# A change to a kernel

A Trainium2 kernel in raw Bass. Each change is traced through the code before it is run; then its result is given, and at the end why.

## The inputs

From the reference program:

~~~python
kernel_name = 'mk_hybrid_d2_jaxref_r8_187ce4'
~~~

The reference program's inputs, by name, type and shape:

~~~text
L0_attn_a_X: float32 [4, 512, 128]
L0_attn_a_Wq: float32 [128, 1024]
L0_attn_a_Wk: float32 [128, 256]
L0_attn_a_Wv: float32 [128, 256]
L0_attn_a_Wpost: float32 [1024, 128]
L0_attn_b_Wq: float32 [128, 256]
L0_attn_b_Wk: float32 [128, 256]
L0_attn_b_Wv: float32 [128, 128]
L0_attn_b_Wo: float32 [128, 128]
L0_attn_b_lambda_q1: float32 [8]
L0_attn_b_lambda_k1: float32 [8]
L0_attn_b_lambda_q2: float32 [8]
L0_attn_b_lambda_k2: float32 [8]
L0_attn_b_gamma: float32 [128]
L0_attn_b_beta: float32 [128]
L0_ffn_W_r: float32 [128, 128]
L0_ffn_W_k: float32 [128, 128]
L0_ffn_W_v: float32 [128, 128]
L0_ffn_mu_r: float32 [128]
L0_ffn_mu_k: float32 [128]
L1_attn_a_cpe1_w: float32 [128, 1, 3]
L1_attn_a_cpe1_b: float32 [128]
L1_attn_a_norm1_g: float32 [128]
L1_attn_a_norm1_b: float32 [128]
L1_attn_a_in_w: float32 [128, 128]
L1_attn_a_in_b: float32 [128]
L1_attn_a_actp_w: float32 [128, 128]
L1_attn_a_actp_b: float32 [128]
L1_attn_a_dwc_w: float32 [128, 1, 3]
L1_attn_a_dwc_b: float32 [128]
L1_attn_a_qk_w: float32 [128, 256]
L1_attn_a_qk_b: float32 [256]
L1_attn_a_lepe_w: float32 [128, 1, 3]
L1_attn_a_lepe_b: float32 [128]
L1_attn_a_out_w: float32 [128, 128]
L1_attn_a_out_b: float32 [128]
L1_attn_a_cpe2_w: float32 [128, 1, 3]
L1_attn_a_cpe2_b: float32 [128]
L1_attn_a_norm2_g: float32 [128]
L1_attn_a_norm2_b: float32 [128]
L1_attn_a_fc1_w: float32 [128, 512]
L1_attn_a_fc1_b: float32 [512]
L1_attn_a_fc2_w: float32 [512, 128]
L1_attn_a_fc2_b: float32 [128]
L1_attn_b_wq_w: float32 [128, 128]
L1_attn_b_wq_b: float32 [128]
L1_attn_b_wk_w: float32 [128, 128]
L1_attn_b_wk_b: float32 [128]
L1_attn_b_wv_w: float32 [128, 128]
L1_attn_b_wv_b: float32 [128]
L1_attn_b_wo_w: float32 [128, 128]
L1_attn_b_wo_b: float32 [128]
L1_ffn_w_router: float32 [128, 8]
L1_ffn_w_gating: float32 [128, 8]
L1_ffn_w_gate: float32 [8, 128, 512]
L1_ffn_w_up: float32 [8, 128, 512]
L1_ffn_w_down: float32 [8, 512, 128]
~~~

## The kernel

This version passes the check below. Parts that the changes do not touch are left out, as marked.

~~~python
from contextlib import ExitStack
import numpy as np
import concourse.bass as bass
from concourse import mybir
P = 128
C = 128
B = 4
T = 512
N = B * T
NT = N // P
TPC = T // P
HH = 4
D8 = 8
DA = 64
NE = 8
FF = 512
FB = FF // P
UNITS = HH * TPC
SPLIT8 = 3
ROWS8 = SPLIT8 * SPLIT8 * D8
SHIFT8 = 96
NSH = 2 * HH
EPS = 1e-5
F32 = mybir.dt.float32
BF16 = mybir.dt.bfloat16
ALU = mybir.AluOpType
ACT = mybir.ActivationFunctionType
AX = mybir.AxisListType
W_COLS = [
# ... lines 30 to 36 left out
K_COLS = [("ident", 128), ("mean", 128), ("rope", 128), ("ropeT", 128), ("block", 128), ("pick", 6)]
V_COLS = [
# ... lines 39 to 44 left out
LAMBDA_INIT = 0.8 - 0.6 * float(np.exp(-0.3 * 11))
def offsets(cols):
    at, out = 0, {}
    for name, n in cols:
        out[name] = (at, n)
        at += n
    return out, at
def run_groups(eng, ng, body, head=2, tail=2):
    loops = (ng - head - tail) // 3
    for g in range(head):
        body(g, g % 3, g // 3)
    with eng.Fori(0, loops) as t:
        for q in range(head, head + 3):
            body(3 * t + q, q % 3, t + q // 3)
    for g in range(3 * loops + head, ng):
        body(g, g % 3, g // 3)
def build(nc, x_in, wts, cst, vec, moe_w, stack_const, ident_bf, out):
    wofs, wn = offsets(W_COLS)
    kofs, kn = offsets(K_COLS)
    with ExitStack() as ctx:
        def sb(name, shape, dt=F32):
            return ctx.enter_context(nc.sbuf_tensor(name, shape, dt))
        sems = {}
        def sem(name):
            if name not in sems:
                sems[name] = ctx.enter_context(nc.semaphore(name))
            return sems[name]
        def dram(name, shape, dt):
            return nc.dram_tensor(name, shape, dt, kind="Internal").ap()
# ... lines 74 to 84 left out
        pbuf = sb("pbuf", [P, 8, T])
# ... lines 86 to 91 left out
        identb = sb("identb", [P, P], BF16)
        wog = xn[:, 0:6 * P].rearrange("p (m n) -> p m n", m=3)
        osum = sq[:, 0:2 * T].rearrange("p (s t) -> p s t", s=2)
        onorm = std[:, 0:2 * T].rearrange("p (s t) -> p s t", s=2)
        maskrow = sq[:, N // 2:N].bitcast(BF16)
        mx = sb("mx", [P, UNITS])
        shift = sb("shift", [P, TPC, 2, HH], BF16)
# ... lines 99 to 101 left out
        rsum = sb("rsum", [P, UNITS])
        ps = ctx.enter_context(nc.psum_tensor("ps", [P, 8, T], F32))
        def w(name, a=0, n=None):
            o, full = wofs[name]
            return wsb[:, o + a:o + a + (full - a if n is None else n)]
        def k(name):
            o, n = kofs[name]
            return ksb[:, o:o + n]
        def v(name):
            i = V_COLS.index(name)
            return vsb[:, i:i + 1]
        def ch(t, c):
            return t[:, c * T:(c + 1) * T]
        def bf_view(at, n):
            return arena[:, at:at + n // 2].bitcast(BF16)
        st_a = [bf_view(1024 * i, 2048).rearrange("p (h t) -> p h t", h=HH) for i in range(3)]
        st_b = [bf_view(3072 + 1024 * i, 2048).rearrange("p (h t) -> p h t", h=HH) for i in range(3)]
        st_c = [bf_view(6144 + 1024 * i, 2048).rearrange("p (h t) -> p h t", h=HH) for i in range(3)]
        ka = [bf_view(9216 + 256 * i, 512) for i in range(3)]
        va = [arena[:, 9984 + 768 * i:9984 + 768 * (i + 1)].rearrange("p (k n) -> p k n", k=TPC) for i in range(3)]
        vn = [arena[:, 9984 + 512 * i:9984 + 512 * (i + 1)].rearrange("p (k h n) -> p k h n", k=TPC, h=HH)
              for i in range(3)]
# ... lines 124 to 132 left out
        score = [ps[:, i, :] for i in range(2)]
        tscore = [ps[:, 2 + i, :] for i in range(2)]
        o_bank = [ps[:, 4 + i, :] for i in range(2)]
        sh_bank, pr_bank = ps[:, 6, :], ps[:, 7, :]
        block = ctx.enter_context(nc.Block())
        dchain = [0]
        def link(dve, ins):
            dchain[0] += 1
            ins.then_inc(sem("dve_chain"), 1)
            dve.wait_ge(sem("dve_chain"), dchain[0])
        def stage_end(eng, s):
            eng.drain().then_inc(sem("stage_done"), 1)
            eng.wait_ge(sem("stage_done"), 5 * s)
        def ln_pe(pe, i, src, src_ready=None):
# ... lines 147 to 156 left out
            for c in range(B):
# ... lines 158 to 162 left out
                last.then_inc(sem("ln_bc"), 1)
        def ln_act(act, i, dst):
            for c in range(B):
                act.wait_ge(sem("ln_cent"), B * i + c + 1)
                nc.scalar.activation(ch(sq, c), ch(dst, c), ACT.Square).then_inc(sem("ln_sq"), 1)
            for c in range(B):
                act.wait_ge(sem("ln_var"), B * i + c + 1)
                nc.scalar.activation(dev[:, TPC * c:TPC * (c + 1)], bankB[c][:, 0:TPC], ACT.Sqrt, bias=v("eps")) \
                    .then_inc(sem("ln_std"), 1)
        def ln_dve(dve, i, src, dst, g=None, b=None):
            for c in range(B):
                dve.wait_ge(sem("ln_mean"), B * i + c + 1)
                nc.vector.tensor_tensor(ch(dst, c), ch(src, c), bankA[c], ALU.subtract).then_inc(sem("ln_cent"), 1)
            for c in range(B):
                dve.wait_ge(sem("ln_std"), B * i + c + 1)
                nc.vector.reciprocal(rdev[:, TPC * c:TPC * (c + 1)], dev[:, TPC * c:TPC * (c + 1)]) \
                    .then_inc(sem("ln_rec"), 1)
            for c in range(B):
# ... lines 181 to 185 left out
                last.then_inc(sem("ln_out"), 1)
        def conv_dve(dve, dst, src, c, center, left, right, bias):
            d, s = ch(dst, c), ch(src, c)
            link(dve, nc.vector.tensor_scalar(d, s, v(center), v(bias), ALU.mult, ALU.add))
# ... lines 190 to 212 left out
        NQA, NKA = 8, 2
        NPA = NQA + NKA
# ... lines 215 to 282 left out
        NGA = 16
        def aload(sp, g, m):
# ... lines 285 to 288 left out
            sp.dma_start(st_c[m][0:DA], a_k[bass.ds(g, 1), 0].rearrange("g d t -> d g t")
                         .broadcast_to([DA, HH, T])).then_inc(s, 16)
            sp.dma_start(va[m][:, :, DA:2 * DA], a_v[bass.ds(g, 1)].rearrange("g p k d -> (g p) k d")).then_inc(s, 16)
        def a_sp(sp):
            for m in range(3):
# ... lines 294 to 297 left out
            def body(g, m, o):
                if isinstance(g, int) and g + 2 >= NGA:
                    return
                if not (isinstance(g, int) and g == 0):
                    sp.wait_ge(sem("a_av"), UNITS * g)
                aload(sp, g + 2, (m + 2) % 3)
            run_groups(sp, NGA, body)
            sp.wait_ge(sem("a_sel"), 48)
        def a_pe(pe):
            def pass1(m, u, slot):
                h, i = u // TPC, u % TPC
                q = slice(i * P, (i + 1) * P)
                nc.tensor.matmul(score[slot], st_a[m][:, h, q], ka[m], start=True, stop=False)
                nc.tensor.matmul(score[slot], st_b[m][0:DA, h, q], st_c[m][0:DA, h, :], start=False,
                                 stop=True).then_inc(sem("a_s"), 1)
            def values(g, m, u, first):
                h, i = u // TPC, u % TPC
                pe.wait_ge(sem("a_exp"), UNITS * g + u + 1)
                if i == 0 and not (first and h < 2):
                    pe.wait_ge(sem("a_oset"), HH * g + h - 1)
                o = DA if h % 2 == 0 else 0
                nc.tensor.matmul(o_bank[h % 2], va[m][:, i, o:o + P], pbuf[:, u % 4, :], start=(i == 0),
                                 stop=(i == TPC - 1)).then_inc(sem("a_av"), 1)
            def turn_sums(g, pair):
                pe.wait_ge(sem("a_oset"), HH * g + 2 * pair + 2)
                for i in range(TPC):
                    for j in range(2):
                        last = nc.tensor.matmul(sh_bank[:, 2 * i + j:2 * i + j + 1], osum[:, j, i * P:(i + 1) * P],
                                                k("pick")[:, HH + j:HH + j + 1], start=True, stop=True)
                last.then_inc(sem("a_sums"), 1)
            def spread(g, pair):
                pe.wait_ge(sem("a_rec"), 2 * g + pair + 1)
                for i in range(TPC):
                    for j in range(2):
                        last = nc.tensor.matmul(sh_bank[DA * j:DA * j + DA, i * P:(i + 1) * P],
                                                rsum[:, 2 * i + j:2 * i + j + 1].broadcast_to([P, DA]), k("ident"),
                                                start=True, stop=True)
                last.then_inc(sem("a_spread"), 1)
            def project(g, m, pair, first):
                if pair == 0:
                    pe.wait_ge(sem("a_wset"), g + 1)
                    if not first:
                        pe.wait_ge(sem("a_add"), g)
                pe.wait_ge(sem("a_norm"), HH * g + 2 * pair + 2)
                nc.tensor.matmul(pr_bank, wog[:, m, pair * P:(pair + 1) * P], onorm[:, pair, :],
                                 start=(pair == 0), stop=(pair == 1)).then_inc(sem("a_pr"), 1)
            def turn_shift(g):
                pe.wait_ge(sem("a_shift"), g + 1)
                for i in range(TPC):
                    last = nc.tensor.matmul(sh_bank[0:NSH, i * P:(i + 1) * P], shift[:, i, :, :], identb[:, :],
                                            start=True, stop=True)
                last.then_inc(sem("a_turn"), 1)
            pe.wait_ge(sem("a_got0"), 80)
            for u in range(UNITS):
                if u >= 2:
                    pe.wait_ge(sem("a_max"), u - 1)
                pass1(0, u, u % 2)
            turn_shift(0)
            def body(g, m, o):
                first = isinstance(g, int) and g == 0
                last = isinstance(g, int) and g == NGA - 1
                m1 = (m + 1) % 3
                if first:
                    pe.wait_ge(sem("a_sel"), 48)
                    pe.wait_ge(sem("a_ones"), 1)
                if not last:
                    pe.wait_ge(sem(f"a_got{m1}"), 80 * (o + (m + 1) // 3 + 1))
                for u in range(UNITS):
                    h, i = u // TPC, u % TPC
                    if not last:
                        pe.wait_ge(sem("a_max"), UNITS * (g + 1) + u - 1)
                        pass1(m1, u, u % 2)
                    if i == 0:
                        pe.wait_ge(sem("a_shset"), HH * g + h + 1)
                    if not (first and u < 2):
                        pe.wait_ge(sem("a_exp"), UNITS * g + u - 1)
                    q = slice(i * P, (i + 1) * P)
                    nc.tensor.matmul(tscore[u % 2], ka[m][:, q], st_a[m][:, h, :], start=True, stop=False)
                    nc.tensor.matmul(tscore[u % 2], st_c[m][0:DA + NSH, h, q], st_b[m][0:DA + NSH, h, :],
                                     start=False, stop=True).then_inc(sem("a_t"), 1)
                    if u >= 1:
                        values(g, m, u - 1, first)
                    if not first and u == 1:
                        pe.wait_ge(sem("a_shset"), HH * g + HH)
                        turn_sums(g - 1, 1)
                    if not first and u == 3:
                        spread(g - 1, 1)
                    if not first and u == 5:
                        project(g - 1, (m + 2) % 3, 1, first)
                    if u == 10:
                        if first:
                            pe.wait_ge(sem("a_shset"), HH)
                        turn_sums(g, 0)
                    if u == 12:
                        spread(g, 0)
                    if u == 14:
                        project(g, m, 0, first)
                if not last:
                    turn_shift(g + 1)
                values(g, m, UNITS - 1, first)
            run_groups(pe, NGA, body)
            turn_sums(NGA - 1, 1)
            spread(NGA - 1, 1)
            project(NGA - 1, (NGA - 1) % 3, 1, False)
        def a_act(act):
            def shifts(g, m):
                act.wait_ge(sem("a_turn"), g + 1)
                for h in range(HH):
                    nc.scalar.activation(st_b[m][DA:DA + NSH, h, :], sh_bank[0:NSH, :], ACT.Copy) \
                        .then_inc(sem("a_shset"), 1)
            shifts(0, 0)
            def body(g, m, o):
                first = isinstance(g, int) and g == 0
                last = isinstance(g, int) and g == NGA - 1
                def copy_out(h):
                    act.wait_ge(sem("a_av"), UNITS * g + TPC * h + TPC)
                    if not (first and h < 2):
                        act.wait_ge(sem("a_norm"), HH * g + h - 1)
                    nc.scalar.activation(osum[:, h % 2, :], o_bank[h % 2], ACT.Copy).then_inc(sem("a_oset"), 1)
                for u in range(UNITS):
                    act.wait_ge(sem("a_t"), UNITS * g + u + 1)
                    if not (first and u < 4):
                        act.wait_ge(sem("a_av"), UNITS * g + u - 3)
                    nc.scalar.activation(pbuf[:, u % 4, :], tscore[u % 2], ACT.Exp, scale=DA ** -0.5) \
                        .then_inc(sem("a_exp"), 1)
                    if u % TPC == 1 and u > TPC:
                        copy_out(u // TPC - 1)
                if not last:
                    shifts(g + 1, (m + 1) % 3)
                copy_out(HH - 1)
            run_groups(act, NGA, body)
        def a_dve(dve):
            def row_max(n, u):
                dve.wait_ge(sem("a_s"), n)
                h, i = u // TPC, u % TPC
                nc.vector.reduce_max(mx[:, i * HH + h:i * HH + h + 1], score[u % 2], AX.X).then_inc(sem("a_max"), 1)
            def negate(n, g):
                dve.wait_ge(sem("a_max"), n)
                m3 = mx[:, :].rearrange("p (i h) -> p i h", i=TPC)
                nc.vector.tensor_scalar(shift[:, :, 0, :], m3, -1.0, None, ALU.mult).then_inc(sem("a_shift_hi"), 1)
                dve.wait_ge(sem("a_shift_hi"), g + 1)
                nc.vector.scalar_tensor_tensor(shift[:, :, 1, :], m3, -1.0, shift[:, :, 0, :], ALU.mult,
                                               ALU.subtract).then_inc(sem("a_shift"), 1)
            def add(g):
                dve.wait_ge(sem("a_pr"), 2 * g + 2)
                at = (g // HH) * T
                nc.vector.tensor_tensor(x[:, bass.ds(at, T)], x[:, bass.ds(at, T)], pr_bank, ALU.add) \
                    .then_inc(sem("a_add"), 1)
            def recip(g, pair):
                dve.wait_ge(sem("a_sums"), 2 * g + pair + 1)
                nc.vector.reciprocal(rsum[:, 0:2 * TPC], sh_bank[:, 0:2 * TPC]).then_inc(sem("a_rec"), 1)
            def norm(g, pair, first):
                dve.wait_ge(sem("a_spread"), 2 * g + pair + 1)
                if not first:
                    dve.wait_ge(sem("a_pr"), 2 * g + pair - 1)
                for j in range(2):
                    r = slice(DA * j, DA * j + DA)
                    nc.vector.tensor_tensor(onorm[r, pair, :], osum[r, j, :], sh_bank[r, :], ALU.mult) \
                        .then_inc(sem("a_norm"), 1)
            for u in range(UNITS):
                row_max(u + 1, u)
            negate(UNITS, 0)
            def body(g, m, o):
                first = isinstance(g, int) and g == 0
                last = isinstance(g, int) and g == NGA - 1
                for u in range(UNITS):
                    if not last:
                        row_max(UNITS * (g + 1) + u + 1, u)
                    if not first and u == 2:
                        recip(g - 1, 1)
                    if not first and u == 3:
                        norm(g - 1, 1, isinstance(g, int) and g == 1)
                    if not first and u == 5:
                        add(g - 1)
                    if u == 11:
                        recip(g, 0)
                    if u == 12:
                        norm(g, 0, first)
                if not last:
                    negate(UNITS * (g + 2), g + 1)
            run_groups(dve, NGA, body)
            recip(NGA - 1, 1)
            norm(NGA - 1, 1, False)
            add(NGA - 1)
# ... lines 482 to 486 left out
            def body(g, m, o):
                if not (isinstance(g, int) and g < 3):
                    pool.wait_ge(sem("a_pr"), 2 * g - 4)
                kv = g % HH
                nc.gpsimd.tensor_copy(wog[:, m, :], wsb[:, bass.ds(kv * (2 * P) + wofs["a_wpost"][0], 2 * P)]) \
                    .then_inc(sem("a_wset"), 1)
            run_groups(pool, NGA, body, 3, 0)
        class Narrow:
# ... lines 495 to 501 left out
            def s(self, name):
                return sem(f"n_{name}")
            def base(self, name):
                if self.before is None:
                    return 0
                e = self.before
                if name[:3] == "got":
                    return 96 * len(range(int(name[3]), e.ng, 3))
                if name[:3] == "put":
                    return 32 * (e.np // 4)
                once = {"mask": 1, "maskput": 16, "rows": 96, "ones": 1, "vproj": NT, "vset": NT}
                if name in once:
                    return once[name]
                if name in ("proj", "full", "rest", "mid", "hi", "lo"):
                    return e.np
                return e.ng * {"s": UNITS, "max": UNITS, "t": UNITS, "exp": UNITS, "shset": HH, "av": TPC}.get(name, 1)
# ... lines 518 to 647 left out
                def body(g, m, o):
                    if isinstance(g, int) and g + 2 >= self.ng:
                        return
                    if not (isinstance(g, int) and g == 0):
                        sp.wait_ge(self.s("t"), self.base("t") + UNITS * g)
                    self.load(sp, g + 2, (m + 2) % 3)
                run_groups(sp, self.ng, body)
            def main_pe(self, pe):
                def pass1(m, u):
                    i, h = u // HH, u % HH
                    nc.tensor.matmul(score[u % 2], st_a[m][0:ROWS8 + 2, h, i * P:(i + 1) * P],
                                     st_c[m][0:ROWS8 + 2, h, :], start=True, stop=True).then_inc(self.s("s"), 1)
                def values(g, m, i, first):
                    pe.wait_ge(self.s("exp"), self.base("exp") + UNITS * g + HH * (i + 1))
                    if i == 0:
                        pe.wait_ge(self.s("vst"), self.base("vst") + g + 1)
                        if not first:
                            pe.wait_ge(self.s("oset"), self.base("oset") + g)
                    for h in range(HH):
                        last = nc.tensor.matmul(o_bank[0][32 * h:32 * h + 32, :], vn[m][:, i, h, :],
                                                pbuf[:, HH * (i % 2) + h, :], start=(i == 0), stop=(i == TPC - 1))
                    last.then_inc(self.s("av"), 1)
                def turn_sums(g):
                    pe.wait_ge(self.s("oset"), self.base("oset") + g + 1)
                    for i in range(TPC):
                        last = nc.tensor.matmul(o_bank[1][:, HH * i:HH * i + HH], osum[:, 0, i * P:(i + 1) * P],
                                                k("pick")[:, 0:HH], start=True, stop=True)
                    last.then_inc(self.s("sums"), 1)
                def spread(g):
                    pe.wait_ge(self.s("rec"), self.base("rec") + g + 1)
                    for i in range(TPC):
                        for j in range(HH):
                            last = nc.tensor.matmul(o_bank[1][32 * j:32 * j + 32, i * P:(i + 1) * P],
                                                    rsum[:, HH * i + j:HH * i + j + 1].broadcast_to([P, 32]),
                                                    k("ident"), start=True, stop=True)
                    last.then_inc(self.s("spread"), 1)
                def project(g, m, first):
                    pe.wait_ge(self.s("norm"), self.base("norm") + g + 1)
                    if not first:
                        pe.wait_ge(self.s("add"), self.base("add") + g)
                    nc.tensor.matmul(pr_bank, wog[:, m, 0:P], onorm[:, 0, :], start=True, stop=True) \
                        .then_inc(self.s("pr"), 1)
                def turn_shift(g):
                    pe.wait_ge(self.s("shift"), self.base("shift") + g + 1)
                    for i in range(TPC):
                        last = nc.tensor.matmul(sh_bank[0:NSH, i * P:(i + 1) * P], shift[:, i, :, :], identb[:, :],
                                                start=True, stop=True)
                    last.then_inc(self.s("turn"), 1)
                pe.wait_ge(self.s("got0"), self.base("got0") + 96)
                for u in range(UNITS):
                    if u >= 2:
                        pe.wait_ge(self.s("max"), self.base("max") + u - 1)
                    pass1(0, u)
                turn_shift(0)
                def body(g, m, o):
                    first = isinstance(g, int) and g == 0
                    last = isinstance(g, int) and g == self.ng - 1
                    m1 = (m + 1) % 3
                    if not last:
                        pe.wait_ge(self.s(f"got{m1}"), self.base(f"got{m1}") + 96 * (o + (m + 1) // 3 + 1))
                    for u in range(UNITS):
                        i, h = u // HH, u % HH
                        if not last:
                            pe.wait_ge(self.s("max"), self.base("max") + UNITS * (g + 1) + u - 1)
                            pass1(m1, u)
                        if i == 0:
                            pe.wait_ge(self.s("shset"), self.base("shset") + HH * g + h + 1)
                        if not (first and u < 2):
                            pe.wait_ge(self.s("exp"), self.base("exp") + UNITS * g + u - 1)
                        nc.tensor.matmul(tscore[u % 2], st_c[m][0:SHIFT8 + NSH, h, i * P:(i + 1) * P],
                                         st_a[m][0:SHIFT8 + NSH, h, :], start=True, stop=True).then_inc(self.s("t"), 1)
                        if u == 2 and not first:
                            turn_sums(g - 1)
                        if u == 6 and not first:
                            spread(g - 1)
                        if u == 11 and not first:
                            project(g - 1, (m + 2) % 3, isinstance(g, int) and g == 1)
                        if h == 1 and i >= 1:
                            values(g, m, i - 1, first)
                    if not last:
                        turn_shift(g + 1)
                    values(g, m, TPC - 1, first)
                run_groups(pe, self.ng, body)
                turn_sums(self.ng - 1)
                spread(self.ng - 1)
                project(self.ng - 1, (self.ng - 1) % 3, False)
            def main_act(self, act):
                def shifts(g, m):
                    act.wait_ge(self.s("turn"), self.base("turn") + g + 1)
                    for h in range(HH):
                        nc.scalar.activation(st_a[m][SHIFT8:SHIFT8 + NSH, h, :], sh_bank[0:NSH, :], ACT.Copy) \
                            .then_inc(self.s("shset"), 1)
                shifts(0, 0)
                def body(g, m, o):
                    first = isinstance(g, int) and g == 0
                    last = isinstance(g, int) and g == self.ng - 1
                    for u in range(UNITS):
                        act.wait_ge(self.s("t"), self.base("t") + UNITS * g + u + 1)
                        if u % HH == 0 and not (first and u < 2 * HH):
                            act.wait_ge(self.s("av"), self.base("av") + TPC * g + u // HH - 1)
                        nc.scalar.activation(pbuf[:, u % 8, :], tscore[u % 2], ACT.Exp, scale=D8 ** -0.5) \
                            .then_inc(self.s("exp"), 1)
                    if not last:
                        shifts(g + 1, (m + 1) % 3)
                    act.wait_ge(self.s("av"), self.base("av") + TPC * g + TPC)
                    if not first:
                        act.wait_ge(self.s("norm"), self.base("norm") + g)
                    nc.scalar.activation(osum[:, 0, :], o_bank[0], ACT.Copy).then_inc(self.s("oset"), 1)
                run_groups(act, self.ng, body)
            def main_dve(self, dve):
                def row_max(n, u):
                    dve.wait_ge(self.s("s"), self.base("s") + n)
                    nc.vector.reduce_max(mx[:, u:u + 1], score[u % 2], AX.X).then_inc(self.s("max"), 1)
                def negate(n, g):
                    dve.wait_ge(self.s("max"), self.base("max") + n)
                    m3 = mx[:, :].rearrange("p (i h) -> p i h", i=TPC)
                    nc.vector.tensor_scalar(shift[:, :, 0, :], m3, -1.0, None, ALU.mult).then_inc(self.s("shift_hi"), 1)
                    dve.wait_ge(self.s("shift_hi"), self.base("shift_hi") + g + 1)
                    nc.vector.scalar_tensor_tensor(shift[:, :, 1, :], m3, -1.0, shift[:, :, 0, :], ALU.mult,
                                                   ALU.subtract).then_inc(self.s("shift"), 1)
                def recip(g):
                    dve.wait_ge(self.s("sums"), self.base("sums") + g + 1)
                    nc.vector.reciprocal(rsum[:, :], o_bank[1][:, 0:UNITS]).then_inc(self.s("rec"), 1)
                def norm(g, first):
                    dve.wait_ge(self.s("spread"), self.base("spread") + g + 1)
                    if not first:
                        dve.wait_ge(self.s("pr"), self.base("pr") + g)
                    nc.vector.tensor_tensor(onorm[:, 0, :], osum[:, 0, :], o_bank[1], ALU.mult) \
                        .then_inc(self.s("norm"), 1)
                def add(g):
                    dve.wait_ge(self.s("pr"), self.base("pr") + g + 1)
                    at = (g // self.gpb) * T
                    dst = x if self.masked else acc_narrow
                    nc.vector.tensor_tensor(dst[:, bass.ds(at, T)], dst[:, bass.ds(at, T)], pr_bank, ALU.add) \
                        .then_inc(self.s("add"), 1)
                for u in range(UNITS):
                    row_max(u + 1, u)
                negate(UNITS, 0)
                def body(g, m, o):
                    first = isinstance(g, int) and g == 0
                    last = isinstance(g, int) and g == self.ng - 1
                    for u in range(UNITS):
                        if not last:
                            row_max(UNITS * (g + 1) + u + 1, u)
                        if u == 4 and not first:
                            recip(g - 1)
                        if u == 8 and not first:
                            norm(g - 1, isinstance(g, int) and g == 1)
                        if u == 13 and not first:
                            add(g - 1)
                    if not last:
                        negate(UNITS * (g + 2), g + 1)
                run_groups(dve, self.ng, body)
                recip(self.ng - 1)
                norm(self.ng - 1, False)
                add(self.ng - 1)
            def main_pool(self, pool):
                def body(g, m, o):
                    b = g // self.gpb
                    gb = g % self.gpb
                    if not (isinstance(g, int) and g < 3):
                        pool.wait_ge(self.s("pr"), self.base("pr") + g - 2)
                    vt = ub[0]
                    if self.masked:
                        src = vt[:, bass.ds(b * T + gb * (HH * D8), (TPC - 1) * C + HH * D8)]
                        for i in range(TPC):
                            nc.gpsimd.tensor_copy(vn[m][:, i, :, 0:D8],
                                                  src[:, i * C:i * C + HH * D8].rearrange("p (h d) -> p h d", h=HH))
                    else:
                        src = vt[:, bass.ds(b * T + gb * (2 * D8), (TPC - 1) * C + 2 * D8)]
                        for i in range(TPC):
                            for s2 in range(2):
                                nc.gpsimd.tensor_copy(
                                    vn[m][:, i, :, 0:D8].rearrange("p (h s) d -> p h s d", s=2)[:, :, s2, :],
                                    src[:, i * C:i * C + 2 * D8].rearrange("p (h d) -> p h d", h=2))
                    nc.gpsimd.tensor_copy(wog[:, m, 0:P], wsb[:, bass.ds(gb * P + wofs[f"{self.n}_wo"][0], P)]) \
                        .then_inc(self.s("vst"), 1)
# ... lines 825 to 868 left out
        EQ, EK = ub
        KF = pb[0]
        TOK = pb[1]
        KT = [parts_out[:, 2 * j:2 * j + 2, :, :].rearrange("p a b t -> p (a b t)").bitcast(F32)[:, 0:T]
# ... lines 873 to 876 left out
        def sub(t, c):
            return t[:, c * P:(c + 1) * P]
# ... lines 879 to 1033 left out
        NU = NE * FB
# ... lines 1035 to 1110 left out
                def scaled(e):
                    dve.wait_ge(sem("e_w"), cc * NE + e + 1)
                    nc.vector.tensor_tensor(xs[e % 2], xn[:, at], w_bank, ALU.mult).then_inc(sem("e_xs"), 1)
# ... lines 1114 to 1295 left out
def kernel(**inputs):
# ... lines 1297 to 1301 left out
    def narrow(wt, tensors):
        return wt.reshape(C, tensors, 4, HH, D8).transpose(0, 1, 2, 4, 3).reshape(C, -1)
    def narrow_vec(b):
        return b.reshape(4, HH, D8).transpose(0, 2, 1).reshape(-1)
# ... lines 1306 to 1352 left out
    aps = [nc.dram_tensor(n, t.shape, mybir.dt.from_np(t.dtype), kind="ExternalInput").ap() for n, t in arrays.items()]
    out = nc.dram_tensor("out", (B, T, C), F32, kind="ExternalOutput").ap()
    build(nc, *aps, out)
    got = run_bass_kernel_spmd(nc, [arrays], core_ids=[0])
    return got.results[0]["out"]
~~~

## The check

Each version is built for the chip and then run in the instruction-level simulator with its race detector on. The run must end, and the outputs must be finite and agree with the reference within bounds. A version can fail by a data race, a semaphore race, a deadlock, NaN or inf, wrong values, a read of memory that it has not written, or a refusal by the build. The simulator fills memory that was never written with NaN and refuses most reads of bytes that still belong to an earlier tile. The race detector takes semaphore waits and drains, with what follows from them, as order. Queue order serves between TensorE's matmuls and transposes, except in the row-tile case below; on another engine it does not order a compute instruction's write after an earlier compute instruction's read, whatever the distance. It also counts as data races, when nothing orders them, two engines on one PSUM bank and 32-partition quadrant, reads included; two matmuls from different row tiles of one tiling mode into one bank and quadrant; and two Pool instructions in which different Q7 cores both read or both write the same 16 partitions, the cores being counted from each operand's start partition. A wait on an engine's compute instruction covers its earlier compute instructions. Most reads of SBUF or PSUM bytes last written under another tensor's name are refused, padding included.

## Change 1, to the kernel above

~~~diff
--- before.py
+++ after.py
@@ -16,6 +16,8 @@
 FF = 512
 FB = FF // P
 UNITS = HH * TPC
+LEAD_A = 3
+LEAD_N = 6
 SPLIT8 = 3
 ROWS8 = SPLIT8 * SPLIT8 * D8
 SHIFT8 = 96
@@ -134,6 +136,9 @@
         tscore = [ps[:, 2 + i, :] for i in range(2)]
         o_bank = [ps[:, 4 + i, :] for i in range(2)]
         sh_bank, pr_bank = ps[:, 6, :], ps[:, 7, :]
+        n_score = [ps[:, i, :] for i in range(3)]
+        n_tscore = [ps[:, 3 + i, :] for i in range(3)]
+        n_o, n_x = ps[:, 6, :], ps[:, 7, :]
         block = ctx.enter_context(nc.Block())
         dchain = [0]
         def link(dve, ins):
@@ -348,25 +353,26 @@
                                             start=True, stop=True)
                 last.then_inc(sem("a_turn"), 1)
             pe.wait_ge(sem("a_got0"), 80)
-            for u in range(UNITS):
+            for u in range(UNITS + LEAD_A):
                 if u >= 2:
                     pe.wait_ge(sem("a_max"), u - 1)
-                pass1(0, u, u % 2)
-            turn_shift(0)
+                if u == UNITS:
+                    turn_shift(0)
+                    pe.wait_ge(sem("a_got1"), 80)
+                pass1(u // UNITS, u % UNITS, u % 2)
             def body(g, m, o):
                 first = isinstance(g, int) and g == 0
-                last = isinstance(g, int) and g == NGA - 1
-                m1 = (m + 1) % 3
                 if first:
                     pe.wait_ge(sem("a_sel"), 48)
                     pe.wait_ge(sem("a_ones"), 1)
-                if not last:
-                    pe.wait_ge(sem(f"a_got{m1}"), 80 * (o + (m + 1) // 3 + 1))
                 for u in range(UNITS):
                     h, i = u // TPC, u % TPC
-                    if not last:
-                        pe.wait_ge(sem("a_max"), UNITS * (g + 1) + u - 1)
-                        pass1(m1, u, u % 2)
+                    ahead, u1 = 1 + (u + LEAD_A) // UNITS, (u + LEAD_A) % UNITS
+                    if not (isinstance(g, int) and g + ahead >= NGA):
+                        if u1 == 0:
+                            pe.wait_ge(sem(f"a_got{(m + 2) % 3}"), 80 * (o + (m + 2) // 3 + 1))
+                        pe.wait_ge(sem("a_max"), UNITS * (g + ahead) + u1 - 1)
+                        pass1((m + ahead) % 3, u1, u1 % 2)
                     if i == 0:
                         pe.wait_ge(sem("a_shset"), HH * g + h + 1)
                     if not (first and u < 2):
@@ -377,25 +383,27 @@
                                      start=False, stop=True).then_inc(sem("a_t"), 1)
                     if u >= 1:
                         values(g, m, u - 1, first)
-                    if not first and u == 1:
+                    elif not first:
+                        values(g - 1, (m + 2) % 3, UNITS - 1, False)
+                    if not first and u == 3:
                         pe.wait_ge(sem("a_shset"), HH * g + HH)
                         turn_sums(g - 1, 1)
-                    if not first and u == 3:
+                    if not first and u == 5:
                         spread(g - 1, 1)
-                    if not first and u == 5:
+                    if not first and u == 7:
                         project(g - 1, (m + 2) % 3, 1, first)
-                    if u == 10:
+                    if u == 11:
                         if first:
                             pe.wait_ge(sem("a_shset"), HH)
                         turn_sums(g, 0)
-                    if u == 12:
+                    if u == 13:
                         spread(g, 0)
-                    if u == 14:
+                    if u == 15:
                         project(g, m, 0, first)
-                if not last:
-                    turn_shift(g + 1)
-                values(g, m, UNITS - 1, first)
+                        if not (isinstance(g, int) and g == NGA - 1):
+                            turn_shift(g + 1)
             run_groups(pe, NGA, body)
+            values(NGA - 1, (NGA - 1) % 3, UNITS - 1, False)
             turn_sums(NGA - 1, 1)
             spread(NGA - 1, 1)
             project(NGA - 1, (NGA - 1) % 3, 1, False)
@@ -406,26 +414,31 @@
                     nc.scalar.activation(st_b[m][DA:DA + NSH, h, :], sh_bank[0:NSH, :], ACT.Copy) \
                         .then_inc(sem("a_shset"), 1)
             shifts(0, 0)
+            def copy_out(g, h, first):
+                act.wait_ge(sem("a_av"), UNITS * g + TPC * h + TPC)
+                if not (first and h < 2):
+                    act.wait_ge(sem("a_norm"), HH * g + h - 1)
+                nc.scalar.activation(osum[:, h % 2, :], o_bank[h % 2], ACT.Copy).then_inc(sem("a_oset"), 1)
             def body(g, m, o):
                 first = isinstance(g, int) and g == 0
-                last = isinstance(g, int) and g == NGA - 1
-                def copy_out(h):
-                    act.wait_ge(sem("a_av"), UNITS * g + TPC * h + TPC)
-                    if not (first and h < 2):
-                        act.wait_ge(sem("a_norm"), HH * g + h - 1)
-                    nc.scalar.activation(osum[:, h % 2, :], o_bank[h % 2], ACT.Copy).then_inc(sem("a_oset"), 1)
                 for u in range(UNITS):
                     act.wait_ge(sem("a_t"), UNITS * g + u + 1)
                     if not (first and u < 4):
                         act.wait_ge(sem("a_av"), UNITS * g + u - 3)
                     nc.scalar.activation(pbuf[:, u % 4, :], tscore[u % 2], ACT.Exp, scale=DA ** -0.5) \
                         .then_inc(sem("a_exp"), 1)
-                    if u % TPC == 1 and u > TPC:
-                        copy_out(u // TPC - 1)
-                if not last:
+                    if u == 1 and not first:
+                        copy_out(g - 1, 3, False)
+                    if u == 7:
+                        copy_out(g, 0, first)
+                    if u == 9:
+                        copy_out(g, 1, first)
+                    if u == 14:
+                        copy_out(g, 2, first)
+                if not (isinstance(g, int) and g == NGA - 1):
                     shifts(g + 1, (m + 1) % 3)
-                copy_out(HH - 1)
             run_groups(act, NGA, body)
+            copy_out(NGA - 1, 3, False)
         def a_dve(dve):
             def row_max(n, u):
                 dve.wait_ge(sem("a_s"), n)
@@ -438,6 +451,7 @@
                 dve.wait_ge(sem("a_shift_hi"), g + 1)
                 nc.vector.scalar_tensor_tensor(shift[:, :, 1, :], m3, -1.0, shift[:, :, 0, :], ALU.mult,
                                                ALU.subtract).then_inc(sem("a_shift"), 1)
+                dve.wait_ge(sem("a_shift"), g + 1)
             def add(g):
                 dve.wait_ge(sem("a_pr"), 2 * g + 2)
                 at = (g // HH) * T
@@ -454,27 +468,28 @@
                     r = slice(DA * j, DA * j + DA)
                     nc.vector.tensor_tensor(onorm[r, pair, :], osum[r, j, :], sh_bank[r, :], ALU.mult) \
                         .then_inc(sem("a_norm"), 1)
-            for u in range(UNITS):
-                row_max(u + 1, u)
-            negate(UNITS, 0)
+            for u in range(UNITS + LEAD_A):
+                if u == UNITS:
+                    negate(UNITS, 0)
+                row_max(u + 1, u % UNITS)
             def body(g, m, o):
                 first = isinstance(g, int) and g == 0
-                last = isinstance(g, int) and g == NGA - 1
                 for u in range(UNITS):
-                    if not last:
-                        row_max(UNITS * (g + 1) + u + 1, u)
-                    if not first and u == 2:
+                    ahead, u1 = 1 + (u + LEAD_A) // UNITS, (u + LEAD_A) % UNITS
+                    if not (isinstance(g, int) and g + ahead >= NGA):
+                        row_max(UNITS * (g + ahead) + u1 + 1, u1)
+                        if u1 == UNITS - 1:
+                            negate(UNITS * (g + 2), g + 1)
+                    if not first and u == 4:
                         recip(g - 1, 1)
-                    if not first and u == 3:
+                    if not first and u == 6:
                         norm(g - 1, 1, isinstance(g, int) and g == 1)
-                    if not first and u == 5:
+                    if not first and u == 8:
                         add(g - 1)
-                    if u == 11:
+                    if u == 12:
                         recip(g, 0)
-                    if u == 12:
+                    if u == 14:
                         norm(g, 0, first)
-                if not last:
-                    negate(UNITS * (g + 2), g + 1)
             run_groups(dve, NGA, body)
             recip(NGA - 1, 1)
             norm(NGA - 1, 1, False)
@@ -655,7 +670,7 @@
             def main_pe(self, pe):
                 def pass1(m, u):
                     i, h = u // HH, u % HH
-                    nc.tensor.matmul(score[u % 2], st_a[m][0:ROWS8 + 2, h, i * P:(i + 1) * P],
+                    nc.tensor.matmul(n_score[(m + u) % 3], st_a[m][0:ROWS8 + 2, h, i * P:(i + 1) * P],
                                      st_c[m][0:ROWS8 + 2, h, :], start=True, stop=True).then_inc(self.s("s"), 1)
                 def values(g, m, i, first):
                     pe.wait_ge(self.s("exp"), self.base("exp") + UNITS * g + HH * (i + 1))
@@ -664,100 +679,112 @@
                         if not first:
                             pe.wait_ge(self.s("oset"), self.base("oset") + g)
                     for h in range(HH):
-                        last = nc.tensor.matmul(o_bank[0][32 * h:32 * h + 32, :], vn[m][:, i, h, :],
+                        last = nc.tensor.matmul(n_o[32 * h:32 * h + 32, :], vn[m][:, i, h, :],
                                                 pbuf[:, HH * (i % 2) + h, :], start=(i == 0), stop=(i == TPC - 1))
                     last.then_inc(self.s("av"), 1)
                 def turn_sums(g):
                     pe.wait_ge(self.s("oset"), self.base("oset") + g + 1)
+                    if not (isinstance(g, int) and g == self.ng - 1):
+                        pe.wait_ge(self.s("shset"), self.base("shset") + HH * g + 2 * HH)
+                    else:
+                        pe.wait_ge(self.s("add"), self.base("add") + g)
                     for i in range(TPC):
-                        last = nc.tensor.matmul(o_bank[1][:, HH * i:HH * i + HH], osum[:, 0, i * P:(i + 1) * P],
+                        last = nc.tensor.matmul(n_x[:, HH * i:HH * i + HH], osum[:, 0, i * P:(i + 1) * P],
                                                 k("pick")[:, 0:HH], start=True, stop=True)
                     last.then_inc(self.s("sums"), 1)
                 def spread(g):
                     pe.wait_ge(self.s("rec"), self.base("rec") + g + 1)
                     for i in range(TPC):
                         for j in range(HH):
-                            last = nc.tensor.matmul(o_bank[1][32 * j:32 * j + 32, i * P:(i + 1) * P],
+                            last = nc.tensor.matmul(n_x[32 * j:32 * j + 32, i * P:(i + 1) * P],
                                                     rsum[:, HH * i + j:HH * i + j + 1].broadcast_to([P, 32]),
                                                     k("ident"), start=True, stop=True)
                     last.then_inc(self.s("spread"), 1)
-                def project(g, m, first):
+                def project(g, m):
                     pe.wait_ge(self.s("norm"), self.base("norm") + g + 1)
-                    if not first:
-                        pe.wait_ge(self.s("add"), self.base("add") + g)
-                    nc.tensor.matmul(pr_bank, wog[:, m, 0:P], onorm[:, 0, :], start=True, stop=True) \
+                    nc.tensor.matmul(n_x, wog[:, m, 0:P], onorm[:, 0, :], start=True, stop=True) \
                         .then_inc(self.s("pr"), 1)
                 def turn_shift(g):
                     pe.wait_ge(self.s("shift"), self.base("shift") + g + 1)
                     for i in range(TPC):
-                        last = nc.tensor.matmul(sh_bank[0:NSH, i * P:(i + 1) * P], shift[:, i, :, :], identb[:, :],
+                        last = nc.tensor.matmul(n_x[0:NSH, i * P:(i + 1) * P], shift[:, i, :, :], identb[:, :],
                                                 start=True, stop=True)
                     last.then_inc(self.s("turn"), 1)
                 pe.wait_ge(self.s("got0"), self.base("got0") + 96)
-                for u in range(UNITS):
-                    if u >= 2:
-                        pe.wait_ge(self.s("max"), self.base("max") + u - 1)
-                    pass1(0, u)
-                turn_shift(0)
+                for u in range(UNITS + LEAD_N):
+                    if u >= 3:
+                        pe.wait_ge(self.s("max"), self.base("max") + u - 2)
+                    if u == UNITS:
+                        turn_shift(0)
+                        pe.wait_ge(self.s("got1"), self.base("got1") + 96)
+                    pass1(u // UNITS, u % UNITS)
                 def body(g, m, o):
                     first = isinstance(g, int) and g == 0
-                    last = isinstance(g, int) and g == self.ng - 1
-                    m1 = (m + 1) % 3
-                    if not last:
-                        pe.wait_ge(self.s(f"got{m1}"), self.base(f"got{m1}") + 96 * (o + (m + 1) // 3 + 1))
                     for u in range(UNITS):
                         i, h = u // HH, u % HH
-                        if not last:
-                            pe.wait_ge(self.s("max"), self.base("max") + UNITS * (g + 1) + u - 1)
-                            pass1(m1, u)
+                        ahead, u1 = 1 + (u + LEAD_N) // UNITS, (u + LEAD_N) % UNITS
+                        if not (isinstance(g, int) and g + ahead >= self.ng):
+                            if u1 == 0:
+                                got = f"got{(m + 2) % 3}"
+                                pe.wait_ge(self.s(got), self.base(got) + 96 * (o + (m + 2) // 3 + 1))
+                            pe.wait_ge(self.s("max"), self.base("max") + UNITS * (g + ahead) + u1 - 2)
+                            pass1((m + ahead) % 3, u1)
                         if i == 0:
                             pe.wait_ge(self.s("shset"), self.base("shset") + HH * g + h + 1)
-                        if not (first and u < 2):
-                            pe.wait_ge(self.s("exp"), self.base("exp") + UNITS * g + u - 1)
-                        nc.tensor.matmul(tscore[u % 2], st_c[m][0:SHIFT8 + NSH, h, i * P:(i + 1) * P],
+                        if not (first and u < 3):
+                            pe.wait_ge(self.s("exp"), self.base("exp") + UNITS * g + u - 2)
+                        nc.tensor.matmul(n_tscore[(m + u) % 3], st_c[m][0:SHIFT8 + NSH, h, i * P:(i + 1) * P],
                                          st_a[m][0:SHIFT8 + NSH, h, :], start=True, stop=True).then_inc(self.s("t"), 1)
-                        if u == 2 and not first:
+                        if u == 1 and not first:
+                            values(g - 1, (m + 2) % 3, TPC - 1, False)
+                        if h == 2 and i >= 1:
+                            values(g, m, i - 1, first)
+                        if u == 5 and not first:
                             turn_sums(g - 1)
-                        if u == 6 and not first:
+                        if u == 7 and not first:
                             spread(g - 1)
-                        if u == 11 and not first:
-                            project(g - 1, (m + 2) % 3, isinstance(g, int) and g == 1)
-                        if h == 1 and i >= 1:
-                            values(g, m, i - 1, first)
-                    if not last:
-                        turn_shift(g + 1)
-                    values(g, m, TPC - 1, first)
+                        if u == 10 and not first:
+                            project(g - 1, (m + 2) % 3)
+                        if u == 12 and not (isinstance(g, int) and g == self.ng - 1):
+                            if not first:
+                                pe.wait_ge(self.s("add"), self.base("add") + g)
+                            turn_shift(g + 1)
                 run_groups(pe, self.ng, body)
+                values(self.ng - 1, (self.ng - 1) % 3, TPC - 1, False)
                 turn_sums(self.ng - 1)
                 spread(self.ng - 1)
-                project(self.ng - 1, (self.ng - 1) % 3, False)
+                project(self.ng - 1, (self.ng - 1) % 3)
             def main_act(self, act):
-                def shifts(g, m):
+                def shift_row(g, m, h):
                     act.wait_ge(self.s("turn"), self.base("turn") + g + 1)
-                    for h in range(HH):
-                        nc.scalar.activation(st_a[m][SHIFT8:SHIFT8 + NSH, h, :], sh_bank[0:NSH, :], ACT.Copy) \
-                            .then_inc(self.s("shset"), 1)
-                shifts(0, 0)
+                    nc.scalar.activation(st_a[m][SHIFT8:SHIFT8 + NSH, h, :], n_x[0:NSH, :], ACT.Copy) \
+                        .then_inc(self.s("shset"), 1)
+                for h in range(HH):
+                    shift_row(0, 0, h)
+                def copy_out(g, first):
+                    act.wait_ge(self.s("av"), self.base("av") + TPC * g + TPC)
+                    if not first:
+                        act.wait_ge(self.s("norm"), self.base("norm") + g)
+                    nc.scalar.activation(osum[:, 0, :], n_o, ACT.Copy).then_inc(self.s("oset"), 1)
                 def body(g, m, o):
                     first = isinstance(g, int) and g == 0
-                    last = isinstance(g, int) and g == self.ng - 1
                     for u in range(UNITS):
                         act.wait_ge(self.s("t"), self.base("t") + UNITS * g + u + 1)
                         if u % HH == 0 and not (first and u < 2 * HH):
                             act.wait_ge(self.s("av"), self.base("av") + TPC * g + u // HH - 1)
-                        nc.scalar.activation(pbuf[:, u % 8, :], tscore[u % 2], ACT.Exp, scale=D8 ** -0.5) \
+                        nc.scalar.activation(pbuf[:, u % 8, :], n_tscore[(m + u) % 3], ACT.Exp, scale=D8 ** -0.5) \
                             .then_inc(self.s("exp"), 1)
-                    if not last:
-                        shifts(g + 1, (m + 1) % 3)
-                    act.wait_ge(self.s("av"), self.base("av") + TPC * g + TPC)
-                    if not first:
-                        act.wait_ge(self.s("norm"), self.base("norm") + g)
-                    nc.scalar.activation(osum[:, 0, :], o_bank[0], ACT.Copy).then_inc(self.s("oset"), 1)
+                        if u == 3 and not first:
+                            copy_out(g - 1, isinstance(g, int) and g == 1)
+                        if u >= 14 and not (isinstance(g, int) and g == self.ng - 1):
+                            for h in (0, 1) if u == 14 else (2, 3):
+                                shift_row(g + 1, (m + 1) % 3, h)
                 run_groups(act, self.ng, body)
+                copy_out(self.ng - 1, False)
             def main_dve(self, dve):
-                def row_max(n, u):
+                def row_max(n, m, u):
                     dve.wait_ge(self.s("s"), self.base("s") + n)
-                    nc.vector.reduce_max(mx[:, u:u + 1], score[u % 2], AX.X).then_inc(self.s("max"), 1)
+                    nc.vector.reduce_max(mx[:, u:u + 1], n_score[(m + u) % 3], AX.X).then_inc(self.s("max"), 1)
                 def negate(n, g):
                     dve.wait_ge(self.s("max"), self.base("max") + n)
                     m3 = mx[:, :].rearrange("p (i h) -> p i h", i=TPC)
@@ -765,38 +792,40 @@
                     dve.wait_ge(self.s("shift_hi"), self.base("shift_hi") + g + 1)
                     nc.vector.scalar_tensor_tensor(shift[:, :, 1, :], m3, -1.0, shift[:, :, 0, :], ALU.mult,
                                                    ALU.subtract).then_inc(self.s("shift"), 1)
+                    dve.wait_ge(self.s("shift"), self.base("shift") + g + 1)
                 def recip(g):
                     dve.wait_ge(self.s("sums"), self.base("sums") + g + 1)
-                    nc.vector.reciprocal(rsum[:, :], o_bank[1][:, 0:UNITS]).then_inc(self.s("rec"), 1)
+                    nc.vector.reciprocal(rsum[:, :], n_x[:, 0:UNITS]).then_inc(self.s("rec"), 1)
                 def norm(g, first):
                     dve.wait_ge(self.s("spread"), self.base("spread") + g + 1)
                     if not first:
                         dve.wait_ge(self.s("pr"), self.base("pr") + g)
-                    nc.vector.tensor_tensor(onorm[:, 0, :], osum[:, 0, :], o_bank[1], ALU.mult) \
+                    nc.vector.tensor_tensor(onorm[:, 0, :], osum[:, 0, :], n_x, ALU.mult) \
                         .then_inc(self.s("norm"), 1)
                 def add(g):
                     dve.wait_ge(self.s("pr"), self.base("pr") + g + 1)
                     at = (g // self.gpb) * T
                     dst = x if self.masked else acc_narrow
-                    nc.vector.tensor_tensor(dst[:, bass.ds(at, T)], dst[:, bass.ds(at, T)], pr_bank, ALU.add) \
+                    nc.vector.tensor_tensor(dst[:, bass.ds(at, T)], dst[:, bass.ds(at, T)], n_x, ALU.add) \
                         .then_inc(self.s("add"), 1)
-                for u in range(UNITS):
-                    row_max(u + 1, u)
-                negate(UNITS, 0)
+                for u in range(UNITS + LEAD_N):
+                    if u == UNITS:
+                        negate(UNITS, 0)
+                    row_max(u + 1, u // UNITS, u % UNITS)
                 def body(g, m, o):
                     first = isinstance(g, int) and g == 0
-                    last = isinstance(g, int) and g == self.ng - 1
                     for u in range(UNITS):
-                        if not last:
-                            row_max(UNITS * (g + 1) + u + 1, u)
-                        if u == 4 and not first:
+                        ahead, u1 = 1 + (u + LEAD_N) // UNITS, (u + LEAD_N) % UNITS
+                        if not (isinstance(g, int) and g + ahead >= self.ng):
+                            row_max(UNITS * (g + ahead) + u1 + 1, (m + ahead) % 3, u1)
+                            if u1 == UNITS - 1:
+                                negate(UNITS * (g + 2), g + 1)
+                        if u == 6 and not first:
                             recip(g - 1)
                         if u == 8 and not first:
                             norm(g - 1, isinstance(g, int) and g == 1)
-                        if u == 13 and not first:
+                        if u == 11 and not first:
                             add(g - 1)
-                    if not last:
-                        negate(UNITS * (g + 2), g + 1)
                 run_groups(dve, self.ng, body)
                 recip(self.ng - 1)
                 norm(self.ng - 1, False)
~~~

### Trace

1. Hunks in order.
 - Constants `LEAD_A = 3`, `LEAD_N = 6`.
 - New PSUM views: `n_score` banks 0-2, `n_tscore` banks 3-5, `n_o` bank 6, `n_x` bank 7. All lie in the existing `ps`.
 - `a_pe`: pass 1 runs 3 units further ahead. The last `values`, `turn_sums`, `spread`, `project` and `turn_shift` move (banks 0-7; `a_max`, `a_got*`, `a_av`, `a_sums`, `a_turn`).
 - `a_act`: `copy_out` moves to u=1, 7, 9, 14 (`osum`, `o_bank`, `a_oset`).
 - `a_dve`: `row_max` leads by 3; `negate` gains a wait on `a_shift`; recip, norm and add move.
 - `main_pe`, `main_act`, `main_dve`: three-slot score banks, lead 6, and one bank `n_x` for shifts, sums, spreads and projection.

2. Wide pass 1, counts. The prologue issues units 0..18. Unit 16 is `pass1(1, 0, 0)` after `pe.wait_ge(sem("a_max"), 15)`; bank 0 last held unit 14, which is max number 15. Body 0, u=0 gives ahead=1, u1=3, global unit 19, wait 18 (unit 17 reduced). DVE's matching call waits `a_s` >= 20. At u=13, ahead=2 and u1=0: global 32, wait 31 (unit 30). UNITS is even, so parity continues across groups. In the tail, g=14 skips ahead=2 and g=15 skips everything. The last symbolic g is 13, where g+2=15 exists.

3. Are operands loaded? Group g+2 is awaited at u=13 with `80 * (o + (m + 2) // 3 + 1)`. For g=2: slot 1, 80*(0+1+1)=160, the second load of slot 1, group 4. `aload(sp, g + 2, ...)` is issued after `a_av` >= 16g, met by `values(g - 1, ..., UNITS - 1, ...)` at PE u=0, well before u=13. The overwritten slot belonged to g-1, whose final reader is that same `values`. Pass 1 of group 1 now precedes the `a_sel` wait, but reads `st_b` and `st_c` only in `0:DA`; the shift rows are used by the transposed score, still behind `a_sel` and `a_ones`.

4. Does `mx` get overwritten under `negate`? Column 0 of the next group is written directly after it. Queue order would not cover a write after a read there. The new `dve.wait_ge(sem("a_shift"), g + 1)` follows the last reader, so both reads are complete. `shift` itself is rewritten at DVE u=12 of body g; `turn_shift(g)` was issued at PE u=15 of body g-1, and the `a_s` wait on a later pass 1 covers it.

5. Bank 6 (`sh_bank`) in the wide stage, middle group g. `turn_sums(g-1,1)` at u=3 waits `a_shset` >= 4g+4, so ACT is finished reading. recip at DVE u=4 feeds spread at PE u=5; norm at DVE u=6 feeds project at PE u=7 (`a_norm` >= 4g). `turn_sums(g,0)` at u=11 therefore follows that norm. Spread at u=13 waits for recip at DVE u=12. Project at u=15 waits `a_norm` >= 4g+2, and only then does `turn_shift(g + 1)` write. No two engines meet in the bank.

6. Can the wide stage lock? `copy_out(g, 2)` at ACT u=14 waits `a_norm` >= 4g+1, produced by DVE u=14. DVE first needs pass 1 from PE u=14, which needs only the max from DVE u=12; spread at PE u=13 needs recip at DVE u=12. `turn_sums(g,0)` needs `a_oset` >= 4g+2 from ACT u=9. That `copy_out(g,1)` needs av 16g+8 (PE u=8) and norm 4g (DVE u=6). `copy_out(g,0)` needs norm 4g-1 (also DVE u=6), whose spread is at PE u=5. Deferred `copy_out(g-1,3)` needs av 16g from PE u=0, before ACT leaves u=1. Each wait points to something issued earlier, so the suspicion of a cycle fails.

7. `o_bank` and `osum`. `values(g,0)` waits oset 4g-1, that is copies through (g-1,2), all of bank 4's previous use; h=1 at PE u=5 waits 4g, copy (g-1,3). Copy (g,2) overwrites `osum[:,0]` after norm(g,0) j=0; that norm follows spread, which follows the sums read. `pbuf` slot u%4 waits av 16g+u-3, unit u-4 consumed. For g=1, ACT u=0, this is 13: `values(0,12)` was issued in body 0.

8. Narrow slot formula. Global unit 16g+u modulo 3 equals (g+u)%3 because 16%3=1, so `(m + u) % 3` is a continuous rotation. The prologue runs 0..21; unit 16 uses bank 1 in PE and in `row_max(17, 1, 0)`. Body 0, u=0 is unit 22, bank 1, with wait 20: unit 19 reduced. Transposed scores wait exp 16g+u-2, unit n-3 consumed. The exponent reads the same `(m + u) % 3` bank. Banks 0-2, 3-5, 6 and 7 are disjoint.

9. Bank 7 (`n_x`) has the most owners. Body g: `turn_sums(g-1)` at u=5 waits shset 4g+4; recip at DVE u=6; spread at PE u=7; norm at DVE u=8; project at PE u=10 waits norm g; add at DVE u=11 waits pr g; `turn_shift(g + 1)` at PE u=12 waits add g and the new shift; ACT copies rows at u=14 and 15. In body 0 no add exists, but the four shset waits at u=0..3 cover the readers of `turn_shift(0)`. In the last body, `turn_sums(ng-2)` waits 4*ng, exactly the total of row copies. The epilogue's `turn_sums(ng-1)` waits add ng-1, covering the final in-loop add.

10. The removed `add` wait in `project`: is the in-place accumulation into `dst` still ordered between adds on DVE? add(g) waits pr g+1; project(g) follows `turn_shift(g+1)` on PE, which waited add g. For the final project, `turn_sums(ng-1)` supplies the wait. The chain covers the previous add's reads and write.

11. Narrow progress and data. `negate` falls at DVE u=9, ahead of PE u=12's shift wait. `values(g-1,3)` at PE u=1 needs exp 16g; ACT u=4 needs its av 4g. `values(g,0)` at PE u=6 waits oset g, given at ACT u=3; ACT u=8 wants av 4g+1, from that `values`. `values(g,1)` at u=10 serves ACT u=12. Project and `values` for g-3 precede Pool's `pr` g-2 threshold for `vn` and `wog`. `got` at u=10 is one load behind `t` >= 16g. Groups g-1 and g+2 share a slot, and that t count covers g-1's matmul readers. `mx` has the same completion wait as in step 4.

12. New operands and semaphores. All PSUM reads are on ACT or DVE, float32 slices within one bank, and `n_x[0:NSH, :]` starts at partition 0. Matmul outputs are written at the same partitions as before. Totals per group stay shset 4, av 4, s/max/t/exp 16, others 1, so `base()` remains exact. The Trainium skill's PSUM page calls for guarding by bank and quadrant; steps 5 and 9 meet that.

13. Stage entry and any preceding V projection are left out; no printed line shows a conflict there.

14. Weighing: no fault follows from the printed lines. The riskiest new access is `turn_shift(g+1)` into bank 7 after add(g-1), closed by `pe.wait_ge(self.s("add"), self.base("add") + g)`; next is the early rewrite of `mx`, closed by the added shift wait. The forecast is a pass.

Verdict before the run: it passes the check (chance of passing: 86 in 100).

### Result

The version passed the check.

## Why change 1 passed

A near version failed with a data race:

~~~text
PsumBankConflict: PSUM bank conflict (core 0): PE WRITE(ps) and the earlier DVE READ(ps) both use PSUM bank 7, partitions 0-31, and nothing orders them: the earlier instruction is DVE instruction #1227 and engine PE is only synchronized with DVE instructions through #1226.
Prior Instruction I-5512 : DVE TensorTensor wait:S[n_pr]>=31 out=[dt.float32@u_buf_set+3584:[[4096, 128], [1, 512]]] in=[dt.float32@u_buf_set+3584:[[4096, 128], [1, 512]], dt.float32@ps_set+3584:[[4096, 128], [1, 512]]] op=AluOpType.add  update:S[n_add]++1
[cut]
~~~

From that version to this one:

~~~diff
--- before.py
+++ after.py
@@ -687,4 +687,6 @@
                     if not (isinstance(g, int) and g == self.ng - 1):
                         pe.wait_ge(self.s("shset"), self.base("shset") + HH * g + 2 * HH)
+                    else:
+                        pe.wait_ge(self.s("add"), self.base("add") + g)
                     for i in range(TPC):
                         last = nc.tensor.matmul(n_x[:, HH * i:HH * i + HH], osum[:, 0, i * P:(i + 1) * P],
~~~

The tightest place is bank 7, `n_x`, at the end of the narrow stage. It now holds shift rows, sums, spread and projection, so PE's first write to the bank after a projection must follow the DVE `add` that reads that projection.

In the loop, `turn_sums(g-1)` waits for `shset` at `4g+4`. Those row copies need `turn_shift(g)`, which from the second body's use onward follows an `add` wait for `add(g-2)`. The last group has no later `turn_shift`, so the epilogue's `turn_sums(self.ng - 1)` needs `pe.wait_ge(self.s("add"), self.base("add") + g)`, that is `ng-1` adds, through `add(ng-2)`.

The near version lacks only that `else`. Its message names a DVE add reading bank 7, waiting `S[n_pr]>=31`, with PE synchronized one instruction short, through #1226. The fit is `add(ng-2)` against the final `turn_sums`. Likely #1226 is `norm(ng-2)`, which PE awaited in `project`; the last body issues no `row_max` between the two. The message does not name the PE instruction.

Before the change, `turn_sums` wrote `o_bank[1]`, bank 5, while `add` read `pr_bank`, bank 7, and `project` waited for `add`. The deciding rule, one bank and quadrant for two engines needs order, comes from the check and message; the Trainium skill's PSUM page agrees.

On a chip. No chip run of this version is shown, and a pass in the simulator leaves that open.

The trace in hindsight. The forecast was right. Step 9 decided it: it named the `ng-1` wait before the epilogue's `turn_sums`, and the near run shows that exact gap. Step 10 used the same wait for the accumulation order. Recounted: `4g+4` for `turn_sums(g-1)`, `4*ng` in the last body, wait 18 for wide unit 19, wait 20 for narrow unit 22, and `a_norm` at `4g+1` for `copy_out(g, 2)` all hold. The closing step ranked `turn_shift(g+1)` riskiest rather than the epilogue write, though both rest on the `add` count. Step 13 rested on left-out lines for stage entry; the pass settles that doubt in the simulator only. It likewise settles the lock questions of steps 6 and 11 there.

To carry over. When several uses are merged into one PSUM bank and a software-pipelined loop orders them through the next group's work, check the epilogue separately: the last group lacks that next step, so its first write needs its own wait on the bank's last reader, unless an earlier wait of the writing engine already covers that reader.
